# Reordering the Vector engine's LoRA add against the codebook slot search, with the Tensor engine's LoRA products and keep-warm matmuls rescheduled to match

A Trainium2 kernel in raw Bass, reviewed for correctness before it was run.

## The reference

~~~python
import numpy as np
import jax
import jax.numpy as jnp
def _softmax(x, axis=-1):
    return jax.nn.softmax(x, axis=axis)
def _gelu(x):
    return jax.nn.gelu(x, approximate=True)
def _silu(x):
    return jax.nn.silu(x)
def _sigmoid(x):
    return jax.nn.sigmoid(x)
def _layernorm(x, axis=-1, eps=1e-05):
    m = jnp.mean(x, axis=axis, keepdims=True)
    v = jnp.var(x, axis=axis, keepdims=True)
    return (x - m) / jnp.sqrt(v + eps)
def _scatter_add(tgt, idx, src, axis=0):
    return tgt.at[idx].add(src)
def _segment_sum(src, seg, n):
    return jax.ops.segment_sum(src, seg, n)
kernel_name = 'mk_cond_resid_d2_seqx_r8_1b612b'
def setup_inputs(seed: int=0):
    np.random.seed(seed)
    _w = jnp.asarray
    def _rec_inputs():
        import jax
        import jax.numpy as jnp
        _rk = jax.random.key(seed)
        x = -0.000125 + 0.9999 * jax.random.normal(jax.random.fold_in(_rk, 1), (64, 32, 512), jnp.float32)
        _lenS = 32 - jax.random.randint(jax.random.fold_in(_rk, 7), (64,), 0, max(1, 32 // 4) + 1, jnp.int32)
        _lenS2 = 32 - jax.random.randint(jax.random.fold_in(_rk, 8), (64,), 0, max(1, 32 // 4) + 1, jnp.int32)
        condB_codebook = -0.0625 + 0.715345 * jax.random.normal(jax.random.fold_in(_rk, 11), (64,), jnp.float32)
        itok_B_0_15 = jax.random.randint(jax.random.fold_in(_rk, 12), (64,), 0, 16, jnp.int32)
        return (x, condB_codebook, itok_B_0_15)
    x, condB_codebook, itok_B_0_15 = _rec_inputs()
    def _L0_cond_setup():
        import jax, jax.numpy as jnp
        import numpy as np
        GROUP = 128
        LORA_ALPHA = 32.0
        LORA_RANK = 64
        key = jax.random.key(seed)
        k1, k2, k3, k4 = jax.random.split(key, 4)
        O, I = (512, 512)
        x = jax.random.normal(k1, (4, 256, I), dtype=jnp.float32)
        weight = jax.random.normal(k2, (O, I), dtype=jnp.float32) * 0.02
        wg = weight.reshape(O, I // GROUP, GROUP)
        scale_log = jnp.log(jnp.clip(jnp.max(jnp.abs(wg), axis=2, keepdims=True), 1e-05))
        codebook = jnp.array([-1.0, -0.25, 0.0, 1.0], dtype=jnp.float32)
        lora_A = jax.random.normal(k3, (LORA_RANK, I), dtype=jnp.float32) * 0.02
        lora_B = jax.random.normal(k4, (O, LORA_RANK), dtype=jnp.float32) * 0.02
        return {'x': x, 'weight': weight, 'scale_log': scale_log, 'codebook': codebook, 'lora_A': lora_A, 'lora_B': lora_B}
    _L0_cond_all = _L0_cond_setup()
    _L0_cond_in = {k: v for k, v in _L0_cond_all.items() if k in ('weight', 'scale_log', 'lora_A', 'lora_B')}
    del _L0_cond_all
    def _L1_cond_setup():
        import jax, jax.numpy as jnp
        import numpy as np
        B, C, T = (64, 32, 512)
        S, D = (16, 32)
        key = jax.random.key(seed)
        k1, k2, k3 = jax.random.split(key, 3)
        x = jax.random.normal(k1, (B, C, T), dtype=jnp.float32)
        condition = jax.random.randint(k2, (B,), 0, S, dtype=jnp.int64)
        bound = float(np.sqrt(6.0 / C))
        weights = jax.random.uniform(k3, (S, C, D), dtype=jnp.float32, minval=-bound, maxval=bound)
        return {'x': x, 'condition': condition, 'weights': weights}
    _L1_cond_all = _L1_cond_setup()
    _L1_cond_in = {k: v for k, v in _L1_cond_all.items() if k in ('weights',)}
    del _L1_cond_all
    return {'x': x, 'condB_codebook': condB_codebook, 'itok_B_0_15': itok_B_0_15, 'L0_cond_weight': _L0_cond_in['weight'], 'L0_cond_scale_log': _L0_cond_in['scale_log'], 'L0_cond_lora_A': _L0_cond_in['lora_A'], 'L0_cond_lora_B': _L0_cond_in['lora_B'], 'L1_cond_weights': _L1_cond_in['weights']}
def reference(x, condB_codebook, itok_B_0_15, L0_cond_weight, L0_cond_scale_log, L0_cond_lora_A, L0_cond_lora_B, L1_cond_weights):
    import jax
    import jax.numpy as jnp
    def _L0_cond_ref(x, weight, scale_log, codebook, lora_A, lora_B):
        import jax, jax.numpy as jnp
        import numpy as np
        GROUP = 128
        LORA_ALPHA = 32.0
        LORA_RANK = 64
        O, I = weight.shape
        lora_delta = lora_B @ lora_A * (LORA_ALPHA / LORA_RANK)
        cb = codebook / jnp.clip(jnp.max(jnp.abs(codebook)), 1e-08)
        scale = jnp.exp(scale_log)
        wg = (weight + lora_delta).reshape(O, I // GROUP, GROUP)
        normalized = wg / scale
        thresholds = (cb[:-1] + cb[1:]) * 0.5
        idx = jnp.searchsorted(thresholds, normalized, side='left')
        quantized = cb[idx]
        w = jax.lax.stop_gradient(quantized - normalized) + normalized
        w_q = (w * scale).reshape(O, I)
        w_eff = w_q + lora_delta
        return x @ w_eff.T
    def _L1_cond_ref(x, condition, weights):
        import jax, jax.numpy as jnp
        import numpy as np
        B, C, T = (64, 32, 512)
        S, D = (16, 32)
        W = weights[condition]
        return jnp.einsum('bct,bcd->bdt', x, W)
    x = x + _L0_cond_ref(x, L0_cond_weight, L0_cond_scale_log, condB_codebook, L0_cond_lora_A, L0_cond_lora_B)
    x = x + _L1_cond_ref(x, itok_B_0_15, L1_cond_weights)
    return x
_drawn_inputs = setup_inputs
def setup_inputs(seed=0):
    import zlib
    import numpy as np
    out = dict(_drawn_inputs(seed))
    spreads = {}
    factors = {}
    for name, (base, spread) in spreads.items():
        noise = np.random.default_rng([zlib.crc32(name.encode()), seed]).standard_normal(out[name].shape)
        drawn = base * np.exp(spread * noise) if base else spread * noise
        out[name] = jnp.asarray(drawn.astype(out[name].dtype))
    for name, factor in factors.items():
        out[name] = (out[name] * factor).astype(out[name].dtype)
    return out
~~~

## The kernel before

This version passed the check below.

~~~python
from contextlib import ExitStack
import concourse.bass as bass
from concourse import mybir
ALU = mybir.AluOpType
ACT = mybir.ActivationFunctionType
F32 = mybir.dt.float32
F32R = mybir.dt.float32r
I32 = mybir.dt.int32
AX_X = mybir.AxisListType.X
P = 128
BIG = 1.5e38
SLOTS = 8
LORA_SCALE = 32.0 / 64.0
LOG2E = 1.4426950408889634
LN2_HI = 0.693359375
LN2_LO = -2.12194440e-4
ROUND = 1.5 * 2.0 ** 23 + 127.0
EXP_COEFFS = [1 / 5040.0, 1 / 720.0, 1 / 120.0, 1 / 24.0, 1 / 6.0, 0.5, 1.0]
def build(nc, x, codebook, tokens, weight, scale_log, lora_a, lora_b, experts, out):
    B, C, T = x.shape
    O, I = weight.shape
    R = lora_a.shape[0]
    L = codebook.shape[0]
    G = scale_log.shape[1]
    NE = experts.shape[0]
    PB = P // C
    RT = B * C // P
    OC = O // P
    IC = I // P
    HALVES = 2
    HO = O // HALVES
    UH = OC // HALVES
    NB_OUT = 3
    STORES = ((4, 4, 4, 4), (4, 4, 4, 2, 1, 1))
    LT = 2
    POOL_SLOTS = (4, 0)
    KEEP_WARM = 20
    WARM_UP = 10
    Z_FIRST = (11,1,1)
    EARLY = sum(Z_FIRST)
    TURN_AT = (12,14)
    assert G == IC and T == I and L == 64
    x_rows = x.rearrange("b c t -> (b c) t").rearrange("(r p) t -> p r t", p=P)
    out_rows = out.rearrange("b c t -> (b c) t").rearrange("(r p) t -> p r t", p=P)
    picked_dram = nc.dram_tensor("picked_dram", (B, C * C), F32, kind="Internal").ap()
    with ExitStack() as ctx:
        def sb(name, shape, dt=F32):
            return ctx.enter_context(nc.sbuf_tensor(name, shape, dt))
        def bank(name, shape):
            return ctx.enter_context(nc.psum_tensor(name, shape, F32))
        def sem(name):
            return ctx.enter_context(nc.semaphore(name))
        x_sb = sb("x_sb", [P, RT, T])
        w_sb = sb("w_sb", [P, OC, I])
        la_sb = sb("la_sb", [R, I])
        lb_sb = sb("lb_sb", [P, OC, R])
        slog = sb("slog", [P, OC, G])
        cb_raw = sb("cb_raw", [P, L])
        tok_sb = sb("tok_sb", [B, 1], I32)
        picked = sb("picked", [B, C * C])
        blocks = sb("blocks", [P, RT, P])
        ident = sb("ident", [P, P])
        cb = sb("cb", [P, L])
        half_cb = sb("half_cb", [P, L])
        cbmax = sb("cbmax", [P, 2])
        tree = sb("tree", [P, L + 1])
        used = sb("used", [P, L])
        unused = sb("unused", [P, L])
        level = sb("level", [P, L])
        held = sb("held", [P, L + 1])
        step = sb("step", [P, L])
        step_up = sb("step_up", [P, L])
        key = sb("key", [P, L])
        junk = sb("junk", [P, 1 + SLOTS, L])
        top = sb("top", [P, SLOTS])
        top_step = sb("top_step", [P, SLOTS])
        base = sb("base", [P, 1])
        count = sb("count", [P, 1])
        count_i = sb("count_i", [P, 1], I32)
        warm_sb = sb("warm_sb", [P, 1])
        NSC = OC * G
        e_x = sb("e_x", [P, NSC])
        e_t = sb("e_t", [P, NSC])
        e_k = sb("e_k", [P, NSC])
        e_r = sb("e_r", [P, NSC])
        e_2k = sb("e_2k", [P, NSC])
        e_p = sb("e_p", [P, 2, NSC])
        scale = sb("scale", [P, OC, G])
        rscale = sb("rscale", [P, OC, G])
        scale_diag = sb("scale_diag", [P, UH, G, P])
        HI = UH * I
        lbt = sb("lbt", [R, O])
        norm = sb("norm", [P, HI])
        jump = sb("jump", [P, 7, HI])
        acc = sb("acc", [P, HI])
        diff = acc
        quant = w_sb
        m_hi = sb("m_hi", [P, IC, O], F32R)
        m_lo = sb("m_lo", [P, IC, O], F32R)
        z_hi = sb("z_hi", [P, RT, IC, P], F32R)
        z_lo = sb("z_lo", [P, RT, IC, P], F32R)
        z_sb = x_sb
        out_sb = x_sb
        delta_ps = bank("delta_ps", [P, UH, I])
        turn_ps = bank("turn_ps", [P, IC, P])
        z_ps = [bank(f"z_ps{i}", [P, IC, P]) for i in range(2)]
        out_ps = bank("out_ps", [P, NB_OUT, 512])
        turn_bank = [turn_ps[:] if u != 1 else out_ps[:, 2].rearrange("p (i n) -> p i n", i=IC) for u in range(OC)]
        early_z = [z_ps[0][:], z_ps[1][:]] + [out_ps[:, k].rearrange("p (i n) -> p i n", i=IC) for k in range(2)]
        def z_bank_no(r):
            return r % (4 if r < EARLY else 2)
        lora_in = sem("lora_in")
        slog_in = sem("slog_in")
        cb_in = sem("cb_in")
        tok_in = sem("tok_in")
        w_in = [sem(f"w_in{u}") for u in range(OC)]
        XD = RT // LT
        x_in = [sem(f"x_in{i}") for i in range(XD)]
        picked_in = sem("picked_in")
        blocks_clear = sem("blocks_clear")
        picked_ready = sem("picked_ready")
        pool_step = sem("pool_step")
        ident_ready = sem("ident_ready")
        blocks_ready = sem("blocks_ready")
        lbt_turned = sem("lbt_turned")
        lbt_ready = sem("lbt_ready")
        delta_ready = sem("delta_ready")
        delta_used = sem("delta_used")
        picked_out = sem("picked_out")
        scale_ready = sem("scale_ready")
        scale_diag_ready = sem("scale_diag_ready")
        jump_ready = sem("jump_ready")
        pool_sum_ready = sem("pool_sum_ready")
        quant_ready = sem("quant_ready")
        warm = sem("warm")
        z_copied = sem("z_copied")
        turned = sem("turned")
        m_hi_ready = sem("m_hi_ready")
        m_lo_ready = sem("m_lo_ready")
        z_ready = sem("z_ready")
        z_hi_ready = sem("z_hi_ready")
        z_lo_ready = sem("z_lo_ready")
        out_ready = sem("out_ready")
        out_copied = sem("out_copied")
        stored = sem("stored")
        dve_step = sem("dve_step")
        search_step = sem("search_step")
        block = ctx.enter_context(nc.Block())
        @block.sync
        def _(sp):
            sp.dma_start(tok_sb[:], tokens.rearrange("(b o) -> b o", o=1)).then_inc(tok_in, 16)
            sp.dma_start(slog[:], scale_log.rearrange("(u p) g one -> p u (g one)", p=P)).then_inc(slog_in, 16)
            sp.dma_start(lb_sb[:], lora_b.rearrange("(u p) r -> p u r", p=P)).then_inc(lora_in, 16)
            sp.dma_start(la_sb[:], lora_a).then_inc(lora_in, 16)
            def load_w(u):
                sp.dma_start(w_sb[:, u], weight[u * P:(u + 1) * P]).then_inc(w_in[u], 16)
            def load_x(i):
                rows = slice(i * LT, (i + 1) * LT)
                sp.dma_start(x_sb[:, rows], x_rows[:, rows]).then_inc(x_in[i], 16)
            load_w(0)
            load_w(1)
            load_x(0)
            sp.wait_ge(picked_ready, 1)
            sp.dma_start(picked_dram, picked[:]).then_inc(picked_out, 16)
            load_x(1)
            sp.wait_ge(picked_out, 16)
            sp.wait_ge(blocks_clear, 1)
            for q in range(PB):
                sp.dma_start(blocks[q * C:(q + 1) * C, :, q * C:(q + 1) * C],
                             picked_dram.rearrange("(r q) (c d) -> q c r d", q=PB, c=C)[q]
                             ).then_inc(blocks_ready, 16)
            for i in range(2, XD):
                load_x(i)
                if i == XD // 2:
                    load_w(2)
                    load_w(3)
            sent = 0
            for h in range(HALVES):
                r = 0
                for k in STORES[h]:
                    sent += 1
                    sp.wait_ge(out_copied, h * RT + r + k)
                    sp.dma_start(out_rows[:, r:r + k, h * HO:(h + 1) * HO],
                                 out_sb[:, r:r + k, h * HO:(h + 1) * HO]).then_inc(stored, 16)
                    r += k
            sp.wait_ge(stored, 16 * sent)
        @block.gpsimd
        def _(pool):
            nc.gpsimd.memset(ident[:], 0.0).then_inc(pool_step, 1)
            pool.wait_ge(pool_step, 1)
            nc.gpsimd.affine_select(out=ident[:], in_=ident[:], compare_op=ALU.not_equal, fill=1.0, base=0,
                                    pattern=[[-1, P]], channel_multiplier=1).then_inc(ident_ready, 1)
            pool.wait_ge(tok_in, 16)
            nc.gpsimd.indirect_dma_start(picked[:], None, experts.rearrange("e c d -> e (c d)"),
                                         bass.IndirectOffsetOnAxis(ap=tok_sb[:, 0:1], axis=0)).then_inc(picked_in, 16)
            nc.gpsimd.memset(blocks[:], 0.0).then_inc(blocks_clear, 1)
            pool.wait_ge(picked_in, 16)
            diagonal = picked[:, 0:C * C:C + 1]
            nc.gpsimd.tensor_scalar(diagonal, diagonal, 1.0, None, ALU.add).then_inc(picked_ready, 1)
            for s in range(1, POOL_SLOTS[0]):
                pool.wait_ge(jump_ready, s + 1)
                if s > 1:
                    pool.wait_ge(pool_sum_ready, s - 1)
                nc.gpsimd.tensor_tensor(jump[:, 0], jump[:, 0], jump[:, s], ALU.add).then_inc(pool_sum_ready, 1)
            for r in range(RT):
                pool.wait_ge(z_copied, r + 1)
                flat = z_hi[:, r].rearrange("p i n -> p (i n)")
                nc.gpsimd.tensor_tensor(z_lo[:, r].rearrange("p i n -> p (i n)"), z_sb[:, r],
                                        flat.bitcast(F32), ALU.subtract).then_inc(z_lo_ready, 1)
        @block.scalar
        def _(act):
            act.dma_start(cb_raw[:], codebook.rearrange("(o l) -> o l", o=1).broadcast_to([P, L])
                          ).then_inc(cb_in, 16)
            act.wait_ge(ident_ready, 1)
            nc.scalar.activation(warm_sb[:], ident[:, 0:1], ACT.Copy).then_inc(warm, 1)
            act.wait_ge(lbt_turned, 1)
            nc.scalar.activation(lbt[:], turn_ps[0:R].rearrange("p a b -> p (a b)"), ACT.Copy,
                                 scale=LORA_SCALE).then_inc(lbt_ready, 1)
            act.wait_ge(scale_ready, 1)
            for u in range(UH):
                for g in range(G):
                    nc.scalar.activation(scale_diag[:, u, g], ident[:], ACT.Copy,
                                         scale=scale[:, u, g:g + 1]).then_inc(scale_diag_ready, 1)
            def high_z(r):
                act.wait_ge(z_ready, r + 1)
                bank = early_z[z_bank_no(r)]
                nc.scalar.activation(z_hi[:, r], bank, ACT.Copy).then_inc(z_hi_ready, 1)
                nc.scalar.activation(z_sb[:, r], bank.rearrange("p i n -> p (i n)"), ACT.Copy
                                     ).then_inc(z_copied, 1)
            def high_m(u):
                act.wait_ge(turned, u + 1)
                nc.scalar.activation(m_hi[:, :, u * P:(u + 1) * P], turn_bank[u], ACT.Copy).then_inc(m_hi_ready, 1)
            def copy_out(n):
                h, r = n // RT, n % RT
                act.wait_ge(out_ready, n + 1)
                nc.scalar.activation(out_sb[:, r, h * HO:(h + 1) * HO], out_ps[:, n % NB_OUT, 0:HO],
                                     ACT.Copy).then_inc(out_copied, 1)
            for u in range(UH):
                for r in range(sum(Z_FIRST[:u]), sum(Z_FIRST[:u + 1])):
                    high_z(r)
                high_m(u)
            for r in range(sum(Z_FIRST[:UH]), EARLY):
                high_z(r)
            for r in range(RT):
                if r + EARLY < RT:
                    high_z(r + EARLY)
                copy_out(r)
                if r == TURN_AT[0]:
                    high_m(2)
                if r == TURN_AT[1]:
                    high_m(3)
            for n in range(RT, 2 * RT):
                copy_out(n)
        @block.tensor
        def _(pe):
            pe.wait_ge(ident_ready, 1)
            for _ in range(WARM_UP):
                nc.tensor.matmul(delta_ps[:, 0, 0:P], ident[:], ident[:], start=True, stop=True)
            pe.wait_ge(lora_in, 32)
            for u in range(OC):
                last = nc.tensor.transpose(turn_ps[0:R, u, :], lb_sb[:, u, :], ident[:])
            last.then_inc(lbt_turned, 1)
            def delta(u):
                if u == 0:
                    pe.wait_ge(lbt_ready, 1)
                if u == UH:
                    pe.wait_ge(delta_used, 1)
                nc.tensor.matmul(delta_ps[:, u % UH], lbt[:, u * P:(u + 1) * P], la_sb[:], start=True,
                                 stop=True).then_inc(delta_ready, 1)
            def make_z(r):
                pe.wait_ge(x_in[r // (RT // XD)], 16)
                if r == 0:
                    pe.wait_ge(blocks_ready, 16 * PB)
                before = [t for t in range(r) if z_bank_no(t) == z_bank_no(r)]
                if before:
                    pe.wait_ge(z_copied, before[-1] + 1)
                for i in range(IC):
                    last = nc.tensor.matmul(early_z[z_bank_no(r)][:, i, :], x_sb[:, r, i * P:(i + 1) * P], blocks[:, r, :],
                                            start=True, stop=True)
                last.then_inc(z_ready, 1)
            def turn(u):
                pe.wait_ge(quant_ready, u + 1)
                if u == 0:
                    pe.wait_ge(scale_diag_ready, UH * G)
                if u >= UH:
                    pe.wait_ge(m_lo_ready, u if u > UH else 1)
                own = slice(u * P, (u + 1) * P)
                for i in range(IC):
                    chunk = slice(i * P, (i + 1) * P)
                    if u >= UH:
                        last = nc.tensor.transpose(turn_bank[u][:, i, :], quant[:, u, chunk], ident[:])
                        continue
                    nc.tensor.matmul(turn_bank[u][:, i, :], quant[:, u, chunk], scale_diag[:, u, i], start=True, stop=False)
                    if i == u:
                        nc.tensor.matmul(turn_bank[u][:, i, :], ident[:], ident[:], start=False, stop=False)
                    last = nc.tensor.matmul(turn_bank[u][:, i, :], la_sb[:, chunk], lbt[:, own], start=False, stop=True)
                last.then_inc(turned, 1)
            def product(n):
                h, r = n // RT, n % RT
                if r == 0:
                    pe.wait_ge(m_hi_ready, (h + 1) * UH)
                    pe.wait_ge(m_lo_ready, (h + 1) * UH)
                if h == 0:
                    pe.wait_ge(z_hi_ready, r + 1)
                    pe.wait_ge(z_lo_ready, r + 1)
                    before = [t for t in range(EARLY) if z_bank_no(t) == 2 + n]
                    if before:
                        pe.wait_ge(z_copied, before[-1] + 1)
                if n >= NB_OUT:
                    pe.wait_ge(out_copied, n - NB_OUT + 1)
                dst = out_ps[:, n % NB_OUT, 0:HO]
                cols = slice(h * HO, (h + 1) * HO)
                k = 0
                for i in range(IC):
                    for zz, mm in ((z_lo, m_hi), (z_hi, m_lo), (z_hi, m_hi)):
                        last = nc.tensor.matmul(dst, zz[:, r, i, :], mm[:, i, cols], start=(k == 0),
                                                stop=(k == 3 * IC - 1))
                        k += 1
                last.then_inc(out_ready, 1)
            delta(0)
            delta(1)
            delta(2)
            delta(3)
            for _ in range(KEEP_WARM):
                nc.tensor.matmul(out_ps[:, 2, 0:P], ident[:], ident[:], start=True, stop=True)
            make_z(0)
            for r in range(1, Z_FIRST[0]):
                make_z(r)
            turn(0)
            for r in range(Z_FIRST[0], sum(Z_FIRST[:2])):
                make_z(r)
            turn(1)
            for r in range(sum(Z_FIRST[:UH]), EARLY):
                make_z(r)
            for r in range(RT):
                if r + EARLY < RT:
                    make_z(r + EARLY)
                product(r)
                if r == TURN_AT[0]:
                    turn(2)
                if r == TURN_AT[1]:
                    turn(3)
            for n in range(RT, 2 * RT):
                product(n)
        @block.vector
        def _(dve):
            done = [0]
            def run(ins):
                done[0] += 1
                ins.then_inc(dve_step, 1)
                return done[0]
            def need(n):
                dve.wait_ge(dve_step, n)
            V = nc.vector
            dve.wait_ge(slog_in, 16)
            s_in = slog[:].rearrange("p u g -> p (u g)")
            a = run(V.tensor_scalar(e_x[:], s_in, -87.0, 88.0, ALU.max, ALU.min))
            dve.wait_ge(cb_in, 16)
            b = run(V.tensor_reduce(cbmax[:, 0:1], cb_raw[:], AX_X, ALU.max, apply_absolute_value=True))
            need(a)
            a = run(V.tensor_scalar(e_t[:], e_x[:], LOG2E, ROUND, ALU.mult, ALU.add))
            need(b)
            b = run(V.tensor_scalar(cbmax[:, 1:2], cbmax[:, 0:1], 1e-8, None, ALU.max))
            need(a)
            a = run(V.tensor_scalar(e_k[:], e_t[:], ROUND, None, ALU.subtract))
            need(b)
            b = run(V.reciprocal(cbmax[:, 0:1], cbmax[:, 1:2]))
            need(a)
            a = run(V.scalar_tensor_tensor(e_r[:], e_k[:], -LN2_HI, e_x[:], ALU.mult, ALU.add))
            need(b)
            b = run(V.tensor_scalar(cb[:], cb_raw[:], cbmax[:, 0:1], None, ALU.mult))
            need(a)
            a = run(V.scalar_tensor_tensor(e_r[:], e_k[:], -LN2_LO, e_r[:], ALU.mult, ALU.add))
            need(b)
            b = run(V.tensor_scalar(half_cb[:], cb[:], 0.5, None, ALU.mult))
            run(V.tensor_scalar(e_2k[:].bitcast(I32), e_t[:].bitcast(I32), 23, None, ALU.logical_shift_left))
            run(V.memset(tree[:, 0:1], -BIG))
            run(V.memset(tree[:, L:L + 1], BIG))
            run(V.memset(held[:, 0:1], 0.0))
            need(b)
            b = run(V.tensor_tensor(tree[:, 1:L], half_cb[:, 0:L - 1], half_cb[:, 1:L], ALU.add))
            need(a)
            a = run(V.tensor_scalar(e_p[:, 0], e_r[:], EXP_COEFFS[0], None, ALU.mult))
            n_exp = 1
            s = L // 4
            while s >= 1:
                nodes, low, high = tree[:, s:L:2 * s], tree[:, 0:L:2 * s], tree[:, 2 * s:L + 1:2 * s]
                need(b)
                b = run(V.tensor_tensor(nodes, nodes, low, ALU.max))
                need(a)
                a = run(V.scalar_tensor_tensor(e_p[:, n_exp % 2], e_p[:, (n_exp - 1) % 2], EXP_COEFFS[n_exp],
                                               e_r[:], ALU.add, ALU.mult))
                n_exp += 1
                need(b)
                b = run(V.tensor_tensor(nodes, nodes, high, ALU.min))
                s //= 2
            while n_exp < len(EXP_COEFFS):
                need(a)
                a = run(V.scalar_tensor_tensor(e_p[:, n_exp % 2], e_p[:, (n_exp - 1) % 2], EXP_COEFFS[n_exp],
                                               e_r[:], ALU.add, ALU.mult))
                n_exp += 1
            need(b)
            b = run(V.tensor_tensor(used[:], tree[:, 0:L], tree[:, 1:L + 1], ALU.is_lt))
            need(a)
            scale_flat = scale[:].rearrange("p u g -> p (u g)")
            a = run(V.scalar_tensor_tensor(scale_flat, e_p[:, (n_exp - 1) % 2], 1.0, e_2k[:], ALU.add, ALU.mult))
            need(b)
            b = run(V.tensor_scalar(unused[:], used[:], -1.0, 1.0, ALU.mult, ALU.add))
            b2 = run(V.tensor_tensor(level[:], used[:], cb[:], ALU.mult))
            k1 = run(V.tensor_scalar(key[:], used[:], 2 * BIG, -BIG, ALU.mult, ALU.add))
            need(a)
            a = run(V.reciprocal(rscale[:].rearrange("p u g -> p (u g)"), scale_flat))
            dve.sem_inc(scale_ready, 1)
            need(b2)
            b = run(V.tensor_tensor_scan(held[:, 1:L + 1], unused[:], level[:], 0.0, ALU.mult, ALU.add))
            need(k1)
            k1 = run(V.tensor_tensor(key[:], key[:], tree[:, 0:L], ALU.min))
            need(b)
            b = run(V.tensor_tensor(step[:], held[:, 1:L + 1], held[:, 0:L], ALU.subtract))
            need(k1)
            k1 = run(V.max(top[:], key[:]))
            need(b)
            b = run(V.scalar_tensor_tensor(step_up[:], tree[:, 0:L], -BIG, step[:], ALU.is_gt, ALU.mult))
            run(V.scalar_tensor_tensor(junk[:, 0], tree[:, 0:L], -BIG, step[:], ALU.is_equal, ALU.mult,
                                       accum_out=base[:]))
            c = run(V.tensor_reduce(count[:], used[:], AX_X, ALU.add))
            need(max(k1, b))
            for s in range(SLOTS):
                slots_known = run(V.scalar_tensor_tensor(junk[:, 1 + s], key[:], top[:, s:s + 1], step_up[:],
                                                         ALU.is_equal, ALU.mult, accum_out=top_step[:, s:s + 1]))
            need(c)
            run(V.tensor_copy(count_i[:], count[:]))
            delta_flat = delta_ps[:].rearrange("p u i -> p (u i)")
            used_levels = []
            def half_of_w(h):
                return w_sb[:, h * UH:(h + 1) * UH].rearrange("p u i -> p (u i)")
            def by_scale(flat):
                return flat.rearrange("p (k i) -> p k i", i=I // G)
            def of_groups(scales, h):
                one = scales[:, h * UH:(h + 1) * UH].rearrange("p u (g o) -> p (u g) o", o=1)
                return one.broadcast_to([P, UH * G, I // G])
            def add_lora(h):
                for u in range(h * UH, (h + 1) * UH):
                    dve.wait_ge(w_in[u], 16)
                dve.wait_ge(delta_ready, (h + 1) * UH)
                return run(V.tensor_tensor(half_of_w(h), half_of_w(h), delta_flat, ALU.add))
            def normalize(h, lora_added):
                need(lora_added)
                if h == 0:
                    dve.sem_inc(delta_used, 1)
                return run(V.tensor_tensor(by_scale(norm[:]), by_scale(half_of_w(h)), of_groups(rscale, h),
                                           ALU.mult))
            def quantize(h, normalized):
                need(normalized)
                added = {}
                def place(s):
                    return s if s < 4 else 4 + (s - 4) % 3
                def step_over(s):
                    if s - 3 in added and s >= 7:
                        need(added[s - 3])
                    return V.tensor_scalar(jump[:, place(s)], norm[:], top[:, s:s + 1], top_step[:, s:s + 1],
                                           ALU.is_gt, ALU.mult)
                for s in range(POOL_SLOTS[h]):
                    step_over(s).then_inc(jump_ready, 1)
                mine = range(POOL_SLOTS[h], SLOTS)
                j = {s: run(step_over(s)) for s in mine[0:3]}
                need(j[mine[1]])
                a = run(V.scalar_tensor_tensor(acc[:], jump[:, place(mine[0])], base[:, 0:1],
                                               jump[:, place(mine[1])], ALU.add, ALU.add))
                added[mine[0]] = added[mine[1]] = a
                for s in mine[2:]:
                    if s + 1 in mine:
                        j[s + 1] = run(step_over(s + 1))
                    need(max(j[s], a))
                    a = added[s] = run(V.tensor_tensor(acc[:], acc[:], jump[:, place(s)], ALU.add))
                if h == 0:
                    need(slots_known + 1)
                    used_levels.append(dve.value_load(count_i[0:1, 0:1], min_val=1, max_val=L))
                if POOL_SLOTS[h]:
                    need(a)
                    dve.wait_ge(pool_sum_ready, POOL_SLOTS[h] - 1)
                    a = run(V.tensor_tensor(acc[:], acc[:], jump[:, 0], ALU.add))
                need(a)
                with dve.If(used_levels[0] > SLOTS + 1):
                    first = h * (2 * L + 1)
                    V.memset(acc[:], 0.0).then_inc(search_step, 1)
                    with dve.Fori(0, L) as k:
                        V.tensor_scalar(jump[:, 0], norm[:], tree[:, bass.ds(k, 1)], step[:, bass.ds(k, 1)],
                                        ALU.is_gt, ALU.mult).then_inc(search_step, 1)
                        dve.wait_ge(search_step, k * 2 + (first + 2))
                        V.tensor_tensor(acc[:], acc[:], jump[:, 0], ALU.add).then_inc(search_step, 1)
                        dve.wait_ge(search_step, k * 2 + (first + 3))
                if h == 0:
                    for u in range(UH):
                        cols = slice(u * I, (u + 1) * I)
                        n = run(V.tensor_tensor(diff[:, cols], acc[:, cols], norm[:, cols], ALU.subtract))
                        need(n)
                        V.tensor_tensor(quant[:, u], diff[:, cols], norm[:, cols], ALU.add).then_inc(quant_ready, 1)
                    return
                n = run(V.tensor_tensor(diff[:], acc[:], norm[:], ALU.subtract))
                need(n)
                n = run(V.tensor_tensor(acc[:], diff[:], norm[:], ALU.add))
                need(n)
                n = run(V.tensor_tensor(by_scale(norm[:]), by_scale(acc[:]), of_groups(scale, h), ALU.mult))
                need(n)
                for v in range(UH):
                    u = h * UH + v
                    n = run(V.tensor_tensor(quant[:, u], norm[:, v * I:(v + 1) * I], delta_ps[:, v], ALU.add))
                    need(n)
                    own = quant[:, u, u * P:(u + 1) * P]
                    V.tensor_tensor(own, own, ident[:], ALU.add).then_inc(quant_ready, 1)
            def low_m(u):
                dve.wait_ge(m_hi_ready, u + 1)
                cols = slice(u * P, (u + 1) * P)
                V.tensor_tensor(m_lo[:, :, cols], turn_bank[u], m_hi[:, :, cols].bitcast(F32),
                                ALU.subtract).then_inc(m_lo_ready, 1)
            quantize(0, normalize(0, add_lora(0)))
            lora_added = add_lora(1)
            low_m(0)
            normalized = normalize(1, lora_added)
            low_m(1)
            quantize(1, normalized)
            low_m(2)
            low_m(3)
INPUTS = ["x", "condB_codebook", "itok_B_0_15", "L0_cond_weight", "L0_cond_scale_log", "L0_cond_lora_A",
          "L0_cond_lora_B", "L1_cond_weights"]
def kernel(**inputs):
    import numpy as np
    import concourse.bacc as bacc
    from concourse.bass_utils import run_bass_kernel_spmd
    nc = bacc.Bacc("TRN2", target_bir_lowering=False, num_devices=1)
    arrays, args = {}, []
    for name in INPUTS:
        a = np.ascontiguousarray(inputs[name])
        arrays[f"in_{name}"] = a
        args.append(nc.dram_tensor(f"in_{name}", a.shape, mybir.dt.from_np(a.dtype), kind="ExternalInput").ap())
    shape = inputs["x"].shape
    args.append(nc.dram_tensor("out_0", shape, F32, kind="ExternalOutput").ap())
    build(nc, *args)
    r = run_bass_kernel_spmd(nc, [arrays], core_ids=[0])
    return r.results[0]["out_0"]
~~~

## The change

The Vector engine now adds the LoRA delta to the first half of the weight before it works out the eight step sizes, and it releases `delta_ps` after the first slot. The wait on `lora_added` is thereby hidden behind independent work. On the Tensor engine the keep-warm filler is cut from 20 matmuls to two groups of 4 and 6. The LoRA products for the second half are placed between the groups, so that the array stays active while `delta_ps` is handed back. The copy of the level count moves behind the first normalisation under its own step number, `levels_counted`.

~~~diff
--- before.py
+++ after.py
@@ -33,9 +33,9 @@
     NB_OUT = 3
     STORES = ((4, 4, 4, 4), (4, 4, 4, 2, 1, 1))
     LT = 2
     POOL_SLOTS = (4, 0)
-    KEEP_WARM = 20
+    KEEP_WARM = (4, 6)
     WARM_UP = 10
     Z_FIRST = (11,1,1)
     EARLY = sum(Z_FIRST)
     TURN_AT = (12,14)
@@ -320,9 +320,13 @@
             delta(0)
             delta(1)
             delta(2)
             delta(3)
-            for _ in range(KEEP_WARM):
+            for _ in range(KEEP_WARM[0]):
+                nc.tensor.matmul(out_ps[:, 2, 0:P], ident[:], ident[:], start=True, stop=True)
+            delta(2)
+            delta(3)
+            for _ in range(KEEP_WARM[1]):
                 nc.tensor.matmul(out_ps[:, 2, 0:P], ident[:], ident[:], start=True, stop=True)
             make_z(0)
             for r in range(1, Z_FIRST[0]):
                 make_z(r)
@@ -423,14 +427,8 @@
             b = run(V.scalar_tensor_tensor(step_up[:], tree[:, 0:L], -BIG, step[:], ALU.is_gt, ALU.mult))
             run(V.scalar_tensor_tensor(junk[:, 0], tree[:, 0:L], -BIG, step[:], ALU.is_equal, ALU.mult,
                                        accum_out=base[:]))
             c = run(V.tensor_reduce(count[:], used[:], AX_X, ALU.add))
-            need(max(k1, b))
-            for s in range(SLOTS):
-                slots_known = run(V.scalar_tensor_tensor(junk[:, 1 + s], key[:], top[:, s:s + 1], step_up[:],
-                                                         ALU.is_equal, ALU.mult, accum_out=top_step[:, s:s + 1]))
-            need(c)
-            run(V.tensor_copy(count_i[:], count[:]))
             delta_flat = delta_ps[:].rearrange("p u i -> p (u i)")
             used_levels = []
             def half_of_w(h):
                 return w_sb[:, h * UH:(h + 1) * UH].rearrange("p u i -> p (u i)")
@@ -445,10 +443,8 @@
                 dve.wait_ge(delta_ready, (h + 1) * UH)
                 return run(V.tensor_tensor(half_of_w(h), half_of_w(h), delta_flat, ALU.add))
             def normalize(h, lora_added):
                 need(lora_added)
-                if h == 0:
-                    dve.sem_inc(delta_used, 1)
                 return run(V.tensor_tensor(by_scale(norm[:]), by_scale(half_of_w(h)), of_groups(rscale, h),
                                            ALU.mult))
             def quantize(h, normalized):
                 need(normalized)
@@ -473,9 +469,9 @@
                         j[s + 1] = run(step_over(s + 1))
                     need(max(j[s], a))
                     a = added[s] = run(V.tensor_tensor(acc[:], acc[:], jump[:, place(s)], ALU.add))
                 if h == 0:
-                    need(slots_known + 1)
+                    need(levels_counted)
                     used_levels.append(dve.value_load(count_i[0:1, 0:1], min_val=1, max_val=L))
                 if POOL_SLOTS[h]:
                     need(a)
                     dve.wait_ge(pool_sum_ready, POOL_SLOTS[h] - 1)
@@ -513,9 +509,20 @@
                 dve.wait_ge(m_hi_ready, u + 1)
                 cols = slice(u * P, (u + 1) * P)
                 V.tensor_tensor(m_lo[:, :, cols], turn_bank[u], m_hi[:, :, cols].bitcast(F32),
                                 ALU.subtract).then_inc(m_lo_ready, 1)
-            quantize(0, normalize(0, add_lora(0)))
+            lora_added = add_lora(0)
+            need(max(k1, b))
+            for s in range(SLOTS):
+                slots_known = run(V.scalar_tensor_tensor(junk[:, 1 + s], key[:], top[:, s:s + 1], step_up[:],
+                                                         ALU.is_equal, ALU.mult, accum_out=top_step[:, s:s + 1]))
+                if s == 0:
+                    need(lora_added)
+                    dve.sem_inc(delta_used, 1)
+            normalized = normalize(0, lora_added)
+            need(c)
+            levels_counted = run(V.tensor_copy(count_i[:], count[:]))
+            quantize(0, normalized)
             lora_added = add_lora(1)
             low_m(0)
             normalized = normalize(1, lora_added)
             low_m(1)
~~~

## The check

The check is the build for the chip, then a run in the instruction-level simulator with its race detector on. The run must end, and the outputs must be finite and agree with the reference within bounds. The ways it can end:

A. it passes
B. a data race: two accesses to the same memory (SBUF, PSUM or DRAM) that nothing orders, a PSUM bank conflict among them
C. a semaphore race: a wait that different increments can meet, or an increment or clear that is not ordered with a wait and can change what the wait sees
D. deadlock or hang: instructions wait on each other for ever, whether the build finds the cycle, the simulator stops, or the run times out
E. NaN or inf turns up in an output or on the way
F. wrong values: finite, but they differ from the reference by more than the check allows
G. a read of memory that was never written or still holds another tile's data, or an access out of bounds
H. the build refuses the kernel: no space, an operand or instruction that the hardware rules do not allow, or a check of the builder such as low-precision accumulation
I. the chip stops the program with an error

## The review, before the run

**`delta_ps`, the place that deserves the least trust.** The hunk keeps the run `delta(0)`, `delta(1)`, `delta(2)`, `delta(3)` and adds another `delta(2)`, `delta(3)` after `range(KEEP_WARM[0])`. The Tensor engine therefore issues six products, and `delta_ready` climbs to 6.

- Increments 1 and 2 are `delta(0)` and `delta(1)`. `add_lora(0)` waits for 2, which is right.
- Increments 3 and 4 are the first `delta(2)` and `delta(3)`. They follow `pe.wait_ge(delta_used, 1)`, raised after `need(lora_added)`, so they come after the first read of the banks.
- Increments 5 and 6 write both banks of `delta_ps` again. The `u == UH` wait is still `delta_used >= 1`, already met. It orders them after `add_lora(0)` only.

`add_lora(1)` waits `dve.wait_ge(delta_ready, (h + 1) * UH)`, which is 4, and then reads all of `delta_flat`. That wait is satisfied by the first `delta(3)`. Nothing holds the read until 5 and 6 have landed, and nothing holds 5 and 6 until the read is over.

A second path was looked for. Between `delta_used` and `add_lora(1)`, the Vector engine waits on `dve_step`, `pool_sum_ready`, `w_in` and possibly `search_step`. `pool_sum_ready` comes from GpSimd, whose inputs up to there are `jump_ready`, the token DMAs and its own steps. None passes through the Tensor engine. The first later link is `m_hi_ready` in `low_m(0)`, which follows the read.

The pair is therefore unordered, and it is a Tensor write against a Vector read of one PSUM bank. The Trainium skill's PSUM page says such accesses must be guarded by a semaphore per bank, because hardware does not arbitrate.

In simulated time the repeats probably land long before `add_lora(1)`, which follows all of `quantize(0)`. They also write identical values with `start=True`, so the numbers would be right. Only a detector that reasons from semaphores sees the fault. One that merges everything a semaphore has accumulated when the wait is executed could miss it.

**Later reads of `delta_ps`.** `quantize(1)` reads `delta_ps[:, v]` after `low_m(0)` has waited on `m_hi_ready`. That follows `turned`, which follows increments 5 and 6 in Tensor program order. Safe.

**Slot search.** `need(max(k1, b))` still covers `top`, `key` and `step_up`. `add_lora` assigns neither name. `top_step` and `base` are read in `quantize(0)` after `need(normalized)`, a later step than all eight slots. Safe.

**Count.** `need(c)` precedes the copy, and `need(levels_counted)` precedes `value_load`. The name is bound before `quantize` is called. Safe.

**First half of `w_sb` and `norm`.** `normalize(0)` still begins with `need(lora_added)`. `rscale` was written at an earlier step. Safe.

**Deadlock.** `add_lora(0)` needs only two products, which do not depend on `delta_used`. The `sem_inc` in the `s == 0` branch runs once. The second `wait_ge(delta_used, 1)` passes at once. No cycle.

**Semaphore use.** All six `delta_ready` increments come from one engine in order, so which increment satisfies 2 or 4 is fixed. The trouble is uncovered accesses, not an ambiguous wait.

**Filler.** Both groups write `out_ps[:, 2, 0:P]`, which has no reader before `turn(1)` on the same engine. `KEEP_WARM` is indexed at both uses. Safe.

**Build, uninitialised reads, numerics.** There are no new shapes, dtypes or buffers. `lbt` and `la_sb` are not written after their first load. Arithmetic is unchanged.

Chances: A 0.16, B 0.77, C 0.02, D 0.01, E 0.005, F 0.015, G 0.01, H 0.005, I 0.005.
Forecast: B.

## The result

The version failed with a data race.

~~~text
PsumBankConflict: PSUM bank conflict (core 0): DVE READ(delta_ps) and the earlier PE WRITE(delta_ps) both use PSUM bank 0, partitions 0-31, and nothing orders them: the earlier instruction is PE instruction #23 and engine DVE is only synchronized with PE instructions through #18. Two engines may not access one 2048-byte PSUM bank within the same 32-partition quadrant at the same time, reads included and whether or not their bytes overlap (here partitions 0-127 on PE and 0-127 on DVE): the bank is one single-ported RAM per partition and the hardware does not arbitrate. On trn2 the NEFF runs to completion and NRT reports TRAINIUM_NC_ERROR_TYPE_PSUM_COLLISION (NRT_EXEC_COMPLETED_WITH_ERR, code 1004), a colliding read can return corrupted data and a colliding Activation or DVE write is mostly dropped; measured for every pairing of a PE write, an Activation read or write and a DVE read or write in one block, clean across quadrants and across banks. Order the two with a semaphore wait, or put them on different banks. (neuron-cc's scheduler fences such pairs, in a pass concourse does not run; Tile serializes the accesses to each PSUM bank.)
Prior Instruction I-316 :  PE Matmult wait:S[delta_used]>=1 out=[dt.float32@delta_ps_set:[[1024, 128], [1, 512]]] in=[dt.float32@la_sb_set:[[512, 64], [1, 512]], dt.float32@lbt_set+256:[[512, 64], [1, 128]]] start_tensor_calc=True stop_tensor_calc=True tile_size=(64, 128) tile_position=(0, 0)  update:S[delta_ready]++1
Current Instruction I-1072 : DVE TensorTensor wait:S[delta_ready]>=4 out=[dt.float32@w_sb_set+1024:[[2048, 128], [1, 1024]]] in=[dt.float32@w_sb_set+1024:[[2048, 128], [1, 1024]], dt.float32@delta_ps_set:[[1024, 128], [1, 1024]]] op=AluOpType.add  update:S[dve_step]++1
~~~

## The repair

A later version passed the same check. Against the failing version:

~~~diff
--- before.py
+++ after.py
@@ -34,7 +34,7 @@
     STORES = ((4, 4, 4, 4), (4, 4, 4, 2, 1, 1))
     LT = 2
     POOL_SLOTS = (4, 0)
-    KEEP_WARM = (4, 6)
+    KEEP_WARM = (4,6)
     WARM_UP = 10
     Z_FIRST = (11,1,1)
     EARLY = sum(Z_FIRST)
@@ -319,8 +319,6 @@
                 last.then_inc(out_ready, 1)
             delta(0)
             delta(1)
-            delta(2)
-            delta(3)
             for _ in range(KEEP_WARM[0]):
                 nc.tensor.matmul(out_ps[:, 2, 0:P], ident[:], ident[:], start=True, stop=True)
             delta(2)
~~~

## Which parts matter

Each of these was run through the same check:

- only the part of the repair at lines 37 to 37 (from `KEEP_WARM = (4, 6)`) of the failing version: failed with a data race, as before
- only the part of the repair at lines 322 to 323 (from `delta(2)`) of the failing version: passed the check

## Why

**The fault.** The change adds a second `delta(2)`, `delta(3)` after `for _ in range(KEEP_WARM[0]):` but leaves the first pair in place. The Tensor engine therefore runs `delta(0)`, `delta(1)`, `delta(2)`, `delta(3)`, four fillers, and then `delta(2)`, `delta(3)` again. Each call raises `delta_ready` by one, so the semaphore ends at 6.

The reader was not changed. `add_lora(1)` still runs `dve.wait_ge(delta_ready, (h + 1) * UH)`, which is 2 * 2 = 4. The fourth increment belongs to the first `delta(3)`, so the wait does not cover the repeated pair. That pair writes both banks of `delta_ps`, and `add_lora(1)` reads both through `delta_flat`.

**The numbers in the message.** Counting matmuls and transposes on the Tensor engine from 1:

- `WARM_UP` gives #1 to #10.
- The four transposes of `lb_sb` are #11 to #14.
- The first run of `delta` is #15 to #18.
- The first filler group is #19 to #22.
- The repeated `delta(2)` is #23 and the repeated `delta(3)` is #24.

This agrees with "PE instruction #23" and "only synchronized with PE instructions through #18". The operands agree too. `lbt_set+256` is `u * P` with u = 2. `w_sb_set+1024` is the second half of the weight, since `UH` * `I` is 2 * 512.

**Why nothing else orders the pair.** The repeated `delta(2)` waits on `delta_used >= 1`, which the Vector engine raises once, after `need(lora_added)` for the first half. That places the write after the read in `add_lora(0)` and says nothing about `add_lora(1)`. Between that increment and `add_lora(1)`, the Vector engine waits on no semaphore that follows the repeats. The first one that does is `m_hi_ready` in `low_m(0)`, and it comes after the read.

**The repair.** Deleting lines 322 and 323, the first `delta(2)` and `delta(3)`, passed the check on its own. Increments 3 and 4 then come from the only pair that writes the second half, so the wait for 4 covers every write that `add_lora(1)` reads. That pair still waits for `delta_used` before it overwrites the first half. This is a cure: the uncovered writes no longer exist.

The line `KEEP_WARM = (4,6)` changes only a space, and that part alone failed as before.

The rest of the change remains in the repaired version and passes there: the moved slot search, the moved `sem_inc`, `levels_counted` and the split filler. None of it is part of this fault.

**Not settled.** Raising the second wait to 6, or deleting the later pair instead, would also cover the writes by the same counting; neither was run. No times are shown, so it is unknown how far apart the write and the read fell in the simulator. The repeats multiply the same `lbt` and `la_sb` columns as the first pair, so a value error is not expected in the simulator, but no comparison of outputs is shown for this version.

## On a chip

The missing order is real. The Trainium skill's PSUM page says that a Tensor write and a Vector read in one bank and quadrant at the same time raise a collision error, and that the read can return wrong data. Whether the two would overlap on a chip is not shown: by the code, the read comes only after all of `quantize(0)`, and short of an overlap the repeated products rewrite the same values.

## The review in hindsight

The review forecast B and named the exact pair. The step that decided it was counting increments against the wait: "`delta_ready` climbs to 6", while `add_lora(1)` waits for 4, which "is satisfied by the first `delta(3)`".

It then searched for a second path from the repeats to the read, through `dve_step`, `pool_sum_ready`, `w_in` and `search_step`, and found the first link only at `m_hi_ready` in `low_m(0)`. It also kept the PSUM conflict apart from a semaphore race, since all increments come from one engine in order.

It left open that a detector "that merges everything a semaphore has accumulated" might miss the fault. The message shows that this detector did not: it counted synchronisation only through #18, the instruction whose increment makes 4.

## What to carry to other kernels

When a producer's call is copied to a new place, check that the old call is gone, then recount the semaphore's increments against every wait on it. A wait value that was exact before the change covers only the earliest increments afterwards, and a later write to the same bank is left unordered with the reader unless something else orders the two. Rewriting identical values does not excuse it, because PSUM accesses from two engines must be ordered by bank and quadrant whatever the data.
